# A change to a kernel

A Trainium2 kernel in raw Bass. Each change is traced through the code before it is run; then its result is given, and at the end why.

## The inputs

From the reference program:

~~~python
kernel_name = 'mk_seq_postln_d1_jaxref_r2_e5f0d8'
~~~

The reference program's inputs, by name, type and shape:

~~~text
L0_attn_x: float32 [2, 4096, 512]
L0_attn_h_filter: float32 [4, 512]
L0_attn_g_filter: float32 [4, 512]
L0_attn_h_synth: float32 [4, 512]
L0_attn_g_synth: float32 [4, 512]
L0_attn_norm_gamma: float32 [512]
L0_attn_norm_beta: float32 [512]
L0_ffn_w_gate: int32 [1536, 512]
L0_ffn_w_up: int32 [1536, 512]
L0_ffn_w_down: int32 [512, 1536]
~~~

## The kernel

This version passes the check below. Parts that the changes do not touch are left out, as marked.

~~~python
from contextlib import ExitStack
import concourse.bass as bass
from concourse import mybir
P = 128
BATCHES, SEQ, C = 2, 4096, 512
HID = 1536
NC = C // P
NH = HID // P
TOK = 1024
PER_BATCH = SEQ // TOK
ITERS = BATCHES * PER_BATCH
BLK = 512
SUBS = TOK // P
DSUB = BLK // P
M1 = TOK // 2
M2 = TOK // 4
XW = TOK + 6
LW = M1 + 2
QW = M2 + 3
HEAD = 32
LN_EPS = 1e-5
ATTN_EPS = 1e-6
X1_SCALE = 2048.0
H_SCALE = 0.125
WSCALE = 1.0 / 127.0
PIECES = 12
PW = HID
# ... lines 28 to 30 left out
ALU = mybir.AluOpType
ACT = mybir.ActivationFunctionType
H0, G0, S0, T0 = 0, 4, 8, 12
S12, S01, S23, T12, T01, T23 = 16, 17, 18, 19, 20, 21
NCOEF = 22
NEXT, NOW, ANA = "next iteration", "this iteration", "analysis"
BESIDE = {
# ... lines 38 to 57 left out
    (1, 3): [(NEXT, "synth1a", 3)],
    (1, 5): [(NEXT, "synth1b", 3), (ANA, "band2", 0)],
    (1, 6): [(ANA, "band2", 1)],
    (1, 7): [(NEXT, "norm1", 0), (ANA, "band2", 2)],
    (1, 8): [(NEXT, "norm2", 0), (NEXT, "normq", 0), (NEXT, "norm1", 1), (ANA, "band2", 3), (ANA, "exp", 0)],
    (1, 9): [(NEXT, "normx", 0), (NEXT, "norm2", 1), (NEXT, "normq", 1), (NEXT, "norm1", 2)],
    (1, 10): [(NEXT, "norm3", 0), (NEXT, "normx", 1), (NEXT, "norm2", 2), (NEXT, "normq", 2),
              (NEXT, "norm1", 3), (ANA, "keys", 0)],
    (1, 11): [(NEXT, "norm3", 1), (NEXT, "normx", 2), (NEXT, "norm2", 3), (NEXT, "normq", 3)],
    (1, 12): [(NEXT, "norm3", 2), (NEXT, "normx", 3), (ANA, "turn", 0), (ANA, "turn", 1), (ANA, "turn", 2),
              (ANA, "turn", 3)],
    (1, 13): [(ANA, "kv", 0), (NEXT, "norm3", 3), (ANA, "blocks", 0)],
    (1, 14): [(NEXT, "norm1", 4)],
    (1, 15): [(NEXT, "norm1", 5)],
}
OPEN_A, OPEN_B = [("low1", 0)], [("low1", 1), ("band2", 0), ("band2", 1), ("band2", 2), ("band2", 3), ("exp", 0)]
CLOSE = [("keys", 0), ("turn", 0), ("turn", 1), ("turn", 2), ("turn", 3), ("kv", 0)]
FIRST_MIX = [("high1", 0), ("dens", 0), ("high1", 1), ("attend", 0)]
for _c in range(NC):
    FIRST_MIX += [("synth2", _c)] + ([("attend", _c + 1)] if _c + 1 < NC else []) + \
                 [("synth1a", _c), ("synth1b", _c)]
FIRST_NORM = []
for _s in range(7):
    FIRST_NORM += ([("norm3", _s - 3)] if 0 <= _s - 3 < 4 else []) + ([("normx", _s - 2)] if 0 <= _s - 2 < 4 else []) + \
                  ([("norm2", _s - 1), ("normq", _s - 1)] if 0 <= _s - 1 < 4 else []) + \
                  ([("norm1", _s)] if _s < 6 else [])
N_HIGH1, N_LOW1, N_BAND2, N_SYN2, N_SYN1, N_KEYS, N_BLOCKS = 8, 8, 7, 9, 10, 5, 5
AHEAD = PER_BATCH + 1
HEADS = C // HEAD
def mixer_ffn(nc, x_tok, x_chan, taps, gamma, beta, edge, weights, identity, block_mask, head_mask, head_spread,
              out):
    q_dram = nc.dram_tensor("q_scratch", [P, BATCHES, NC, SEQ // 4 + 3], F32, kind="Internal").ap()
    h2_dram = nc.dram_tensor("h2_scratch", [P, BATCHES, NC, SEQ // 4 + 3], F32, kind="Internal").ap()
    with ExitStack() as ctx:
        def sb(name, shape, dt=F32):
            return ctx.enter_context(nc.sbuf_tensor(name, shape, dt))
        def sem(name):
            return ctx.enter_context(nc.semaphore(name))
        w16 = sb("w16", [P, PIECES * PW], F16)
        coef = sb("coef", [P, NC, NCOEF])
# ... lines 98 to 100 left out
        ident = sb("ident", [P, P])
# ... lines 102 to 105 left out
        xa = sb("xa", [P, NC, XW])
        l1 = sb("l1", [P, NC, LW])
        l2 = sb("l2", [P, NC, M2])
        h2 = sb("h2", [P, NC, M2])
        keys = sb("keys", [P, NC, M2])
# ... lines 111 to 141 left out
        h_f = sb("h_f", [P, 2, BLK])
# ... lines 143 to 145 left out
        ps_gu = [[ctx.enter_context(nc.psum_tensor(f"ps_{n}{k}", [P, BLK], F32)) for n in ("gate", "up")]
                 for k in range(2)]
        ps_d = [ctx.enter_context(nc.psum_tensor(f"ps_down{k}", [P, C], F32)) for k in range(2)]
        ps_x = ctx.enter_context(nc.psum_tensor("ps_x", [P, 512], F32))
        ps_y = ctx.enter_context(nc.psum_tensor("ps_y", [P, 512], F32))
        ld_const, zero_pads = sem("ld_const"), sem("zero_pads")
        ld_w = [sem(f"ld_w{n}") for n in range(3)]
        ld_xa = [sem(f"ld_xa{c}") for c in range(NC)]
        ld_xb, ld_q, ld_h2 = sem("ld_xb"), sem("ld_q"), sem("ld_h2")
        ld_xt = [sem(f"ld_xt{n}") for n in range(4)]
        st_q, st_h2 = sem("st_q"), sem("st_h2")
        st_out = [sem(f"st_out{t}") for t in range(DSUB)]
        set_dve, set_pool, coef_ready, w_cast = sem("set_dve"), sem("set_pool"), sem("coef_ready"), sem("w_cast")
        sums_zero = sem("sums_zero")
        l1_first, band2_first, low1_step, band2_step = (sem("l1_first"), sem("band2_first"), sem("low1_step"),
                                                        sem("band2_step"))
        exp_done, keys_step, turned, turn_out = sem("exp_done"), sem("keys_step"), sem("turned"), sem("turn_out")
        kv_ready, kv_added, blocks_step = sem("kv_ready"), sem("kv_added"), sem("blocks_step")
        h1_first, low_first, high1_step = sem("h1_first"), sem("low_first"), sem("high1_step")
        den_ready, den_step, qk_ready, rden_out, att_done = (sem("den_ready"), sem("den_step"), sem("qk_ready"),
                                                             sem("rden_out"), sem("att_done"))
        syn2_step, syn1_step = sem("syn2_step"), sem("syn1_step")
        s_ready, s_stats, s_mv, s_centred = sem("s_ready"), sem("s_stats"), sem("s_mv"), sem("s_centred")
        var1_eps, rstd1, x_beta = sem("var1_eps"), sem("rstd1"), sem("x_beta")
        r_ready, nmean2, r_squares, var2, rstd2, shift2 = (sem("r_ready"), sem("nmean2"), sem("r_squares"),
                                                           sem("var2"), sem("rstd2"), sem("shift2"))
        x1_ready, x1_turned, x1_hi_ready, x1_lo_ready = (sem("x1_ready"), sem("x1_turned"), sem("x1_hi_ready"),
                                                         sem("x1_lo_ready"))
        gu_ready, silu_done, h_mul, hi_done, lo_done = (sem("gu_ready"), sem("silu_done"), sem("h_mul"),
                                                        sem("hi_done"), sem("lo_done"))
        d_ready, z_done, nmean3, z_squares = sem("d_ready"), sem("z_done"), sem("nmean3"), sem("z_squares")
        var3, rstd3, shift3, out_done = sem("var3"), sem("rstd3"), sem("shift3"), sem("out_done")
        def hold(eng, semaphore, value):
            eng.wait_ge(semaphore, value)
            eng.nop(nofuse=True)
        def before(steps):
            def run(names, index, batch):
                for name, n in names:
                    if name in steps:
                        steps[name](index, batch, n)
            return run
        def first(index):
            return isinstance(index, int) and index == 0
        def iterations(eng, body):
            with eng.Fori(0, 2) as i:
                body(i, 0, True, False)
            body(2, 0, True, True)
            body(3, 0, False, True)
            with eng.Fori(PER_BATCH, ITERS - 1) as i:
                body(i, 1, False, False)
            body(ITERS - 1, 1, False, True)
        def beside(b, k, i, batch, analysis, last, steps):
            for which, name, n in BESIDE.get((b, k), []):
                if name not in steps:
                    continue
                if which is NOW:
                    steps[name](i, batch, n)
                elif which is NEXT and not (last and batch == 1):
                    steps[name](i + 1, batch + (1 if last and not analysis else 0), n)
                elif which is ANA and analysis and (name != "blocks" or last):
                    steps[name](i + AHEAD, 1, n)
        block = ctx.enter_context(nc.Block())
        @block.sync
        def _(sp):
            def load_xa(a, c):
                sp.dma_start(xa[:, c, :], x_chan[:, bass.ds(a, 1), c, :]).then_inc(ld_xa[c], 16)
            def low1(a, batch, p):
                if isinstance(a, int) and a == ITERS - 1:
                    return
                hold(sp, low1_step, (2 * a + p) * N_LOW1 + 6)
                load_xa(a + 1, 2 * p)
                load_xa(a + 1, 2 * p + 1)
            def keys_store(a, batch, _):
                at = (a - PER_BATCH * batch) * M2 + 1
                hold(sp, band2_step, (a + 1) * NC * N_BAND2)
                sp.dma_start(h2_dram[:, batch, :, bass.ds(at, M2)], h2[:, :, :]).then_inc(st_h2, 16)
                hold(sp, keys_step, (a + 1) * N_KEYS)
                sp.dma_start(q_dram[:, batch, :, bass.ds(at, M2)], keys[:, :, :]).then_inc(st_q, 16)
            def load_xb(j):
                sp.dma_start(xb[:, :, :], x_chan[:, bass.ds(j, 1), :, :].rearrange("p a c n -> p (a c) n")
                             ).then_inc(ld_xb, 16)
            def load_bands(j, batch):
                at = (j - PER_BATCH * batch) * M2
                hold(sp, st_q, 16 * PER_BATCH * (batch + 1))
                hold(sp, st_h2, 16 * PER_BATCH * (batch + 1))
                sp.dma_start(q_in[:, :, :], q_dram[:, batch, :, bass.ds(at, QW)]).then_inc(ld_q, 16)
                sp.dma_start(h2_in[:, :, :], h2_dram[:, batch, :, bass.ds(at, QW)]).then_inc(ld_h2, 16)
            def load_xt(j, t):
                sp.dma_start(xt[:, t % 4, :], x_tok[bass.ds(j * TOK + t * P, P), :]).then_inc(ld_xt[t % 4], 16)
            def after_norm2(j, batch, t):
                if isinstance(j, int) and j == ITERS - 1 and t >= 4:
                    return
                hold(sp, r_ready, SUBS * j + t + 1)
                load_xt(j + (t + 4) // SUBS, (t + 4) % SUBS)
            def load_weights(a):
                for n in range(3):
                    if not first(a):
                        hold(sp, w_cast, 3 * a)
                    sp.dma_start(stage[:, n * PW:(n + 1) * PW], weights[:, bass.ds((a * 3 + n) * PW, PW)]
                                 ).then_inc(ld_w[n], 16)
            steps = {"low1": low1, "keys": keys_store, "norm2": after_norm2}
            run = before(steps)
            for c in range(NC):
                load_xa(0, c)
            for dst, src in ((coef[:, :, 0:16], taps), (edge_sb[:, :], edge), (ident[:, :], identity),
                             (mask[:, :], block_mask), (head_of[:, :, :], head_mask),
                             (spread[:, :, :], head_spread), (gamma_b[:, :], gamma), (beta_b[:, :], beta)):
                sp.dma_start(dst, src).then_inc(ld_const, 16)
            hold(sp, set_dve, 1)
            for dram in (q_dram, h2_dram):
                for at, width in ((0, 1), (SEQ // 4 + 1, 2)):
                    sp.dma_start(dram[:, :, :, at:at + width], zeros[:, 0:8 * width].rearrange(
                        "p (b c w) -> p b c w", b=BATCHES, c=NC), allow_slow_non_contiguous=True
                        ).then_inc(zero_pads, 16)
            load_xb(0)
            run(OPEN_A, 0, 0)
            load_weights(0)
            run(OPEN_B, 0, 0)
            def analysis(a):
                run(OPEN_A, a, 0)
                load_weights(a)
                run(CLOSE, a - 1, 0)
                run(OPEN_B, a, 0)
            analysis(1)
            with sp.Fori(2, PER_BATCH) as a:
                analysis(a)
            run(OPEN_A, PER_BATCH, 1)
            run(CLOSE, PER_BATCH - 1, 0)
            hold(sp, zero_pads, 64)
            load_bands(0, 0)
            for t in range(4):
                load_xt(0, t)
            run(OPEN_B + CLOSE, PER_BATCH, 1)
            run(FIRST_NORM, 0, 0)
            def body(i, batch, analysis, last):
                more = not (last and batch == 1)
                for b in range(2):
                    for k in range(NH + DSUB):
                        if (b, k) == (0, 0) and more:
                            hold(sp, syn1_step, N_SYN1 * NC * (i + 1))
                            load_xb(i + 1)
                            load_bands(i + 1, batch + (1 if last and not analysis else 0))
                        beside(b, k, i, batch, analysis, last, steps)
                        if k >= NH:
                            t = k - NH
                            B = 2 * i + b
                            hold(sp, out_done, DSUB * B + t + 1)
                            sp.dma_start(out[bass.ds(B * BLK + t * P, P), :], z[:, t, :]).then_inc(st_out[t], 16)
            iterations(sp, body)
            for t in range(DSUB):
                hold(sp, st_out[t], 16 * (2 * ITERS + 1))
        @block.tensor
        def _(pe):
            def turn(a, batch, c):
# ... lines 300 to 311 left out
                for n, src in enumerate((keys[:, c, 0:P], keys[:, c, P:2 * P], l2[:, c, 0:P], l2[:, c, P:2 * P])):
                    mm = pe.transpose(bank[:, n * P:(n + 1) * P], src, ident[:, :])
                mm.then_inc(turned, 1)
            def kv(a, batch, _):
                pe.wait_ge(turn_out, NC * (a + 1))
                for c in range(NC):
                    for n in range(2):
                        mm = pe.matmul(ps_x[:, c * P:(c + 1) * P], kvt[:, c, n * P:(n + 1) * P],
                                       kvt[:, c, (2 + n) * P:(3 + n) * P], start=(n == 0), stop=(n == 1))
                mm.then_inc(kv_ready, 1)
            def dens(j, batch, _):
                pe.wait_ge(ld_q, 16 * (j + 1))
                pe.wait_ge(blocks_step, N_BLOCKS * (batch + 1))
                if first(j):
                    pe.wait_ge(turn_out, NC * AHEAD)
                else:
                    pe.wait_ge(x1_lo_ready, SUBS * j)
                for c in range(NC):
                    mm = pe.matmul(ps_y[0:HEADS, 0:QW], z_heads[:, c, :], q_in[:, c, :], start=(c == 0),
                                   stop=(c == NC - 1))
                mm.then_inc(den_ready, 1)
            def attend(j, batch, c):
                if c == 0:
                    pe.wait_ge(den_step, 2 * (j + 1))
                    if first(j):
                        pe.wait_ge(kv_added, AHEAD)
                    else:
                        pe.wait_ge(s_centred, SUBS * j)
                else:
                    pe.wait_ge(att_done, NC * j + c)
                pe.matmul(ps_y[:, 0:QW], spread[:, c, :], den[:, :], start=True, stop=True)
                pe.matmul(ps_x[:, 0:QW], kv_blocks[:, c, :], q_in[:, c, :], start=True, stop=True
                          ).then_inc(qk_ready, 1)
            def norm1(j, batch, t):
                if t == 0:
                    pe.wait_ge(syn1_step, N_SYN1 * NC * (j + 1))
                    pe.wait_ge(att_done, NC * (j + 1))
                else:
                    pe.wait_ge(s_centred, SUBS * j + t)
                if t == 4 and batch == 0:
                    pe.wait_ge(kv_added, j + AHEAD)
                for c in range(NC):
                    mm = pe.transpose(ps_x[:, c * P:(c + 1) * P], s_chan[:, c, t * P:(t + 1) * P], ident[:, :])
                mm.then_inc(s_ready, 1)
            def norm3(j, batch, t):
                s = SUBS * j + t
                pe.wait_ge(x1_ready, s + 1)
                if t == 0:
                    pe.wait_ge(att_done, NC * (j + 1))
                else:
                    pe.wait_ge(x1_lo_ready, s)
                if t == 3 and batch == 0:
                    pe.wait_ge(turn_out, NC * (j + AHEAD))
                for c in range(NC):
                    mm = pe.transpose(ps_y[:, c * P:(c + 1) * P], x1[:, t, c * P:(c + 1) * P], ident[:, :])
                mm.then_inc(x1_turned, 1)
            steps = {"turn": turn, "kv": kv, "dens": dens, "attend": attend, "norm1": norm1, "norm3": norm3}
            def gate_up(B, b, k):
                if k == 0:
                    pe.wait_ge(x1_hi_ready, DSUB * (B + 1))
                    pe.wait_ge(x1_lo_ready, DSUB * (B + 1))
                pe.wait_ge(h_mul, NH * B + k + 1)
                for g in range(2):
                    for c in range(NC):
                        w = w16[:, (g * NC + c) * PW + k * P:(g * NC + c) * PW + (k + 1) * P]
                        pe.matmul(ps_gu[k % 2][g][:, :], w, x1_hi[:, b, c, :], start=(c == 0), stop=False)
                        mm = pe.matmul(ps_gu[k % 2][g][:, :], w, x1_lo[:, b, c, :], start=False, stop=(c == NC - 1))
                mm.then_inc(gu_ready, 1)
            def down(B, t):
                pe.wait_ge(z_done, DSUB * B + t + 1)
                for k in range(NH):
                    if t == 0 and k >= NH - 3:
                        pe.wait_ge(hi_done, NH * B + k + 1)
                        pe.wait_ge(lo_done, NH * B + k + 1)
                    elif t == 0 and k == 0:
                        pe.wait_ge(hi_done, NH * B + NH - 3)
                        pe.wait_ge(lo_done, NH * B + NH - 3)
                    w = w16[:, 2 * NC * PW + k * C:2 * NC * PW + (k + 1) * C]
                    pe.matmul(ps_d[t % 2][:, :], h_hi[:, k, t * P:(t + 1) * P], w, start=(k == 0), stop=False)
                    mm = pe.matmul(ps_d[t % 2][:, :], h_lo[:, k, t * P:(t + 1) * P], w, start=False,
                                   stop=(k == NH - 1))
                mm.then_inc(d_ready, 1)
            def body(i, batch, analysis, last):
                for b in range(2):
                    for k in range(NH):
                        gate_up(2 * i + b, b, k)
                        beside(b, k, i, batch, analysis, last, steps)
                    for t in range(DSUB):
                        beside(b, NH + t, i, batch, analysis, last, steps)
                        down(2 * i + b, t)
            pe.wait_ge(ld_const, 128)
            run = before(steps)
            run(CLOSE, 0, 0)
            with pe.Fori(1, PER_BATCH) as a:
                run(CLOSE, a, 0)
            run(CLOSE, PER_BATCH, 1)
            run(FIRST_MIX + FIRST_NORM, 0, 0)
            pe.wait_ge(w_cast, PIECES)
            iterations(pe, body)
        @block.scalar
        def _(act):
            def first_tap(dst, src, c, tap, done):
                nc.scalar.activation(dst, src, ACT.Copy, scale=coef[:, c, tap:tap + 1]).then_inc(done, 1)
            def low1(a, batch, p):
                for c in (2 * p, 2 * p + 1):
                    act.wait_ge(ld_xa[c], 16 * (a + 1))
                    if c == 0 and not first(a):
                        act.wait_ge(band2_step, NC * N_BAND2 * a)
                    first_tap(l1[:, c, :], xa[:, c, 0:2 * LW - 1:2], c, H0, l1_first)
            def band2(a, batch, c):
                act.wait_ge(low1_step, (2 * a + c // 2 + 1) * N_LOW1)
                if c == 0 and not first(a):
                    act.wait_ge(keys_step, N_KEYS * a)
                    act.wait_ge(turned, NC * a)
                    act.wait_ge(st_h2, 16 * a)
                first_tap(l2[:, c, :], l1[:, c, 0:2 * M2 - 1:2], c, H0, band2_first)
                first_tap(h2[:, c, :], l1[:, c, 0:2 * M2 - 1:2], c, G0, band2_first)
            def exp(a, batch, _):
                act.wait_ge(band2_step, NC * N_BAND2 * (a + 1))
                nc.scalar.activation(keys[:, :, :], keys[:, :, :], ACT.Exp).then_inc(exp_done, 1)
            def turn(a, batch, c):
                act.wait_ge(turned, NC * a + c + 1)
                if c == 0:
                    if batch == 1 and not (isinstance(a, int) and a == PER_BATCH):
                        act.wait_ge(syn1_step, N_SYN1 * NC * (a - PER_BATCH + 1))
                    if not first(a):
                        act.wait_ge(kv_ready, a)
                nc.scalar.activation(kvt[:, c, :], (ps_x, ps_y)[c % 2][:, :], ACT.Copy).then_inc(turn_out, 1)
            def high1(j, batch, p):
                if p == 0:
                    act.wait_ge(ld_xb, 16 * (j + 1))
                    if not first(j):
                        act.wait_ge(syn1_step, N_SYN1 * NC * j)
                    if first(j):
                        act.wait_ge(kv_ready, AHEAD)
                    elif batch == 0 or isinstance(j, int):
                        act.wait_ge(kv_ready, j + PER_BATCH)
                for c in (2 * p, 2 * p + 1):
                    first_tap(h1[:, c, :], xb[:, c, 0:2 * LW - 1:2], c, G0, h1_first)
            def synth2(j, batch, c):
                if c == 0:
                    act.wait_ge(ld_h2, 16 * (j + 1))
                if not (isinstance(j, int) and NC * j + c < 2):
                    act.wait_ge(syn1_step, N_SYN1 * (NC * j + c - 1))
                u = M2 + 1
                first_tap(low[:, c % 2, 0:2 * u - 1:2], h2_in[:, c, 0:u], c, T01, low_first)
                first_tap(low[:, c % 2, 1:2 * u:2], h2_in[:, c, 0:u], c, T0, low_first)
            def attend(j, batch, c):
                act.wait_ge(qk_ready, NC * j + c + 1)
                if not (isinstance(j, int) and NC * j + c < 2):
                    act.wait_ge(syn2_step, N_SYN2 * (NC * j + c - 1))
                nc.scalar.activation(att[:, c % 2, :], ps_y[:, 0:QW], ACT.Copy).then_inc(rden_out, 1)
            def normq(j, batch, t):
                act.wait_ge(nmean2, SUBS * j + t + 1)
                nc.scalar.activation(junk[:, :], x1[:, t, :], ACT.Square, bias=rs2[:, t, 1:2],
                                     accum_out=rs2[:, t, 2:3]).then_inc(r_squares, 1)
            def normx(j, batch, t):
                act.wait_ge(shift2, SUBS * j + t + 1)
                act.wait_ge(r_squares, SUBS * j + t + 1)
                nc.scalar.activation(x1[:, t, :], x1[:, t, :], ACT.Identity, bias=rs2[:, t, 5:6],
                                     scale=rs2[:, t, 4:5]).then_inc(x1_ready, 1)
            def norm3(j, batch, t):
                act.wait_ge(x1_turned, SUBS * j + t + 1)
                nc.scalar.activation(x1_hi[:, t // DSUB, :, (t % DSUB) * P:(t % DSUB + 1) * P],
                                     ps_y[:, :].rearrange("p (c n) -> p c n", c=NC), ACT.Copy
                                     ).then_inc(x1_hi_ready, 1)
            early = {"low1": low1, "band2": band2, "high1": high1, "attend": attend, "synth2": synth2,
                     "norm3": norm3}
            late = {"exp": exp, "turn": turn, "normq": normq, "normx": normx}
            def cast_weights(a):
                for n in range(3):
                    act.wait_ge(ld_w[n], 16 * (a + 1))
                    nc.scalar.activation(w16[:, bass.ds((a * 3 + n) * PW, PW)], stage[:, n * PW:(n + 1) * PW],
                                         ACT.Copy).then_inc(w_cast, 1)
            def analysis(a):
                run(OPEN_A, a, 0)
                run(CLOSE, a - 1, 0)
                run(OPEN_B, a, 0)
                cast_weights(a)
            act.wait_ge(coef_ready, 6)
            run = before({**early, **late})
            run(OPEN_A + OPEN_B, 0, 0)
            cast_weights(0)
            analysis(1)
            with act.Fori(2, PER_BATCH) as a:
                analysis(a)
            run(OPEN_A, PER_BATCH, 1)
            run(CLOSE, PER_BATCH - 1, 0)
            run(OPEN_B + CLOSE, PER_BATCH, 1)
            run(FIRST_MIX + FIRST_NORM, 0, 0)
            def normalise(B, t):
                act.wait_ge(shift3, DSUB * B + t + 1)
                nc.scalar.activation(z[:, t, :], z[:, t, :], ACT.Identity, bias=rs3[:, t, 5:6],
                                     scale=rs3[:, t, 4:5]).then_inc(out_done, 1)
            def body(i, batch, analysis, last):
                for b in range(2):
                    B = 2 * i + b
                    for k in range(NH):
                        act.wait_ge(gu_ready, NH * B + k + 1)
                        nc.scalar.activation(gate_s[:, k % 2, :], ps_gu[k % 2][0][:, :], ACT.Silu,
                                             scale=WSCALE / X1_SCALE).then_inc(silu_done, 1)
                        beside(b, k, i, batch, analysis, last, early)
                        act.wait_ge(h_mul, NH * B + k + 3)
                        nc.scalar.activation(h_hi[:, k, :], h_f[:, k % 2, :], ACT.Copy).then_inc(hi_done, 1)
                        beside(b, k, i, batch, analysis, last, late)
                    for t in range(DSUB):
                        beside(b, NH + t, i, batch, analysis, last, early)
                        if t > 0:
                            normalise(B, t - 1)
                        beside(b, NH + t, i, batch, analysis, last, late)
                        act.wait_ge(nmean3, DSUB * B + t + 1)
                        nc.scalar.activation(junk[:, :], z[:, t, :], ACT.Square, bias=rs3[:, t, 1:2],
                                             accum_out=rs3[:, t, 2:3]).then_inc(z_squares, 1)
                    normalise(B, DSUB - 1)
            iterations(act, body)
        @block.gpsimd
        def _(pool):
            nc.gpsimd.memset(minus_half[:], -0.5).then_inc(set_pool, 1)
            nc.gpsimd.memset(eps1[:], LN_EPS).then_inc(set_pool, 1)
            nc.gpsimd.memset(minus_part[:], -1.0 / C).then_inc(set_pool, 1)
            pool.wait_ge(set_pool, 3)
            pool.wait_ge(ld_const, 128)
            def norm1(j, batch, t):
                s = SUBS * j + t
                pool.wait_ge(s_mv, s + 1)
                nc.gpsimd.tensor_tensor(rs1[:, t, 0:1], mv1[:, t, 1:2], eps1[:, :], ALU.add).then_inc(var1_eps, 1)
                pool.wait_ge(var1_eps, s + 1)
                nc.gpsimd.tensor_tensor(rs1[:, t, 1:2], rs1[:, t, 0:1], minus_half[:, :], ALU.pow
                                        ).then_inc(rstd1, 1)
            def xbeta(j, batch, t):
                pool.wait_ge(ld_xt[t % 4], 16 * (2 * j + t // 4 + 1))
                nc.gpsimd.tensor_tensor(xt[:, t % 4, :], xt[:, t % 4, :], beta_b[:, :], ALU.add
                                        ).then_inc(x_beta, 1)
            def norm1_and_x(j, batch, t):
                xbeta(j, batch, t)
                norm1(j, batch, t)
            def norm2(j, batch, t):
                pool.wait_ge(r_ready, SUBS * j + t + 1)
                nc.gpsimd.tensor_tensor(rs2[:, t, 1:2], rs2[:, t, 0:1], minus_part[:, :], ALU.mult
                                        ).then_inc(nmean2, 1)
            def scale_and_shift(rs, n, squares, eps, shrink, var, rstd, shift):
                hold(pool, squares, n)
                nc.gpsimd.tensor_scalar(rs[:, 3:4], rs[:, 2:3], shrink / C, eps * shrink, ALU.mult, ALU.add
                                        ).then_inc(var, 1)
                pool.wait_ge(var, n)
                nc.gpsimd.tensor_tensor(rs[:, 4:5], rs[:, 3:4], minus_half[:, :], ALU.pow).then_inc(rstd, 1)
                pool.wait_ge(rstd, n)
                nc.gpsimd.tensor_tensor(rs[:, 5:6], rs[:, 1:2], rs[:, 4:5], ALU.mult).then_inc(shift, 1)
            def normq(j, batch, t):
                scale_and_shift(rs2[:, t, :], SUBS * j + t + 1, r_squares, LN_EPS, X1_SCALE ** -2,
                                var2, rstd2, shift2)
            steps = {"norm1": norm1_and_x, "norm2": norm2, "normq": normq}
            before(steps)(FIRST_NORM, 0, 0)
            def body(i, batch, analysis, last):
                for b in range(2):
                    for k in range(NH + DSUB):
                        beside(b, k, i, batch, analysis, last, steps)
                        if k >= NH:
                            t = k - NH
                            n = DSUB * (2 * i + b) + t + 1
                            pool.wait_ge(z_done, n + 2)
                            nc.gpsimd.tensor_tensor(rs3[:, t, 1:2], rs3[:, t, 0:1], minus_part[:, :], ALU.mult
                                                    ).then_inc(nmean3, 1)
                            scale_and_shift(rs3[:, t, :], n, z_squares, LN_EPS * X1_SCALE ** 2, 1.0,
                                            var3, rstd3, shift3)
            iterations(pool, body)
        @block.vector
        def _(dve):
            V = nc.vector
            V.memset(zeros[:], 0.0).then_inc(set_dve, 1)
            V.memset(kv_sum[:], 0.0).then_inc(h_mul, 2)
            V.memset(z_sum[:], 0.0).then_inc(z_done, 2)
            dve.wait_ge(ld_const, 128)
            for dst, a, b in ((S12, S0 + 1, S0 + 2), (S01, S0, S0 + 1), (S23, S0 + 2, S0 + 3),
                              (T12, T0 + 1, T0 + 2), (T01, T0, T0 + 1), (T23, T0 + 2, T0 + 3)):
                V.tensor_tensor(coef[:, :, dst:dst + 1], coef[:, :, a:a + 1], coef[:, :, b:b + 1], ALU.add
                                ).then_inc(coef_ready, 1)
            dve.wait_ge(coef_ready, 6)
            for t in range(DSUB):
                V.memset(z[:, t, 0:1], 0.0).then_inc(st_out[t], 16)
            def tap(acc, src, c, n, add=None):
                return V.scalar_tensor_tensor(out=acc, in0=src, scalar=coef[:, c, n:n + 1],
                                              in1=acc if add is None else add, op0=ALU.mult, op1=ALU.add)
            def edges(band, j):
                return V.tensor_tensor(band[:, 0:LW:LW - 1], band[:, 0:LW:LW - 1],
                                       edge_sb[:, bass.ds(2 * j, 2)], ALU.mult)
            def pair_taps(dst, src, p, g, j, first_done, step, base):
                for k in range(1, 4):
                    for u in range(2):
                        c = 2 * p + u
                        if k == 1:
                            dve.wait_ge(first_done, NC * j + c + 1)
                        else:
                            dve.wait_ge(step, base + 2 * (k - 2) + u + 1)
                        tap(dst[:, c, :], src[:, c, k:k + 2 * LW - 1:2], c, g + k).then_inc(step, 1)
                for u in range(2):
                    dve.wait_ge(step, base + 5 + u)
                    edges(dst[:, 2 * p + u, :], j).then_inc(step, 1)
            def low1(a, batch, p):
                pair_taps(l1, xa, p, H0, a, l1_first, low1_step, (2 * a + p) * N_LOW1)
            def band2(a, batch, c):
                n = (NC * a + c) * N_BAND2
                dve.wait_ge(low1_step, (2 * a + c // 2 + 1) * N_LOW1)
                dve.wait_ge(band2_first, 2 * (NC * a + c + 1))
                for k in range(1, 4):
                    for which, (band, g) in enumerate(((l2, H0), (h2, G0))):
                        if k > 1:
                            dve.wait_ge(band2_step, n + 2 * (k - 1) + which - 1)
                        tap(band[:, c, :], l1[:, c, k:k + 2 * M2 - 1:2], c, g + k).then_inc(band2_step, 1)
                dve.wait_ge(band2_step, n + 5)
                if c == 0 and not first(a):
                    dve.wait_ge(turned, NC * a)
                    dve.wait_ge(st_q, 16 * a)
                V.tensor_scalar(keys[:, c, :], l2[:, c, :], 0.0, None, ALU.min).then_inc(band2_step, 1)
            def keys_sum(a, batch, _):
                dve.wait_ge(exp_done, a + 1)
                for c in range(NC):
                    V.scalar_tensor_tensor(out=keys[:, c, :], in0=l2[:, c, :], scalar=0.0, in1=keys[:, c, :],
                                           op0=ALU.max, op1=ALU.add, accum_out=z_part[:, c:c + 1]
                                           ).then_inc(keys_step, 1)
                dve.wait_ge(keys_step, N_KEYS * a + NC)
                V.tensor_tensor(z_sum[:, :], z_sum[:, :], z_part[:, :], ALU.add).then_inc(keys_step, 1)
            def kv(a, batch, _):
                dve.wait_ge(kv_ready, a + 1)
                V.tensor_tensor(kv_sum[:, :], ps_x[:, :], kv_sum[:, :], ALU.add).then_inc(kv_added, 1)
            def blocks(a, batch, _):
                dve.wait_ge(kv_added, PER_BATCH * (batch + 1))
                V.tensor_tensor(kv_blocks[:, :, :], kv_sum[:, :].rearrange("p (c n) -> p c n", c=NC),
                                mask[:, None, :].to_broadcast([P, NC, P]), ALU.mult).then_inc(blocks_step, 1)
                dve.wait_ge(keys_step, N_KEYS * PER_BATCH * (batch + 1))
                for c in range(NC):
                    V.tensor_scalar(z_heads[:, c, :], head_of[:, c, :], z_sum[:, c:c + 1], None, ALU.mult
                                    ).then_inc(blocks_step, 1)
            def high1(j, batch, p):
                pair_taps(h1, xb, p, G0, j, h1_first, high1_step, (2 * j + p) * N_HIGH1)
            def dens(j, batch, _):
                dve.wait_ge(den_ready, j + 1)
                V.tensor_scalar(den[:, :], ps_y[0:HEADS, 0:QW], ATTN_EPS, None, ALU.add).then_inc(den_step, 1)
                dve.wait_ge(den_step, 2 * j + 1)
                V.reciprocal(den[:, :], den[:, :]).then_inc(den_step, 1)
            def attend(j, batch, c):
                dve.wait_ge(rden_out, NC * j + c + 1)
                V.tensor_tensor(att[:, c % 2, :], ps_x[:, 0:QW], att[:, c % 2, :], ALU.mult).then_inc(att_done, 1)
            def synth2(j, batch, c):
                n = (NC * j + c) * N_SYN2
# ... lines 657 to 675 left out
                dve.wait_ge(syn2_step, n + 8)
                edges(low[:, c % 2, :], j).then_inc(syn2_step, 1)
            def synth1a(j, batch, c):
                n = (NC * j + c) * N_SYN1
# ... lines 680 to 706 left out
            def aggregate(dst, src, stats, value):
                hold(dve, stats, value)
                return V.bn_aggr(dst, src)
            def norm1(j, batch, t):
                s = SUBS * j + t
                dve.wait_ge(s_ready, s + 1)
                V.bn_stats(st1[:, t, :], ps_x[:, :]).then_inc(s_stats, 1)
                aggregate(mv1[:, t, :], st1[:, t, :], s_stats, s + 1).then_inc(s_mv, 1)
                dve.wait_ge(s_mv, s + 1)
                V.scalar_tensor_tensor(out=x1[:, t, :], in0=ps_x[:, :], scalar=mv1[:, t, 0:1],
                                       in1=gamma_b[:, :], op0=ALU.subtract, op1=ALU.mult).then_inc(s_centred, 1)
            def norm2(j, batch, t):
                s = SUBS * j + t
                dve.wait_ge(s_centred, s + 1)
                dve.wait_ge(x_beta, s + 1)
                dve.wait_ge(rstd1, s + 1)
                V.scalar_tensor_tensor(out=x1[:, t, :], in0=x1[:, t, :], scalar=rs1[:, t, 1:2],
                                       in1=xt[:, t % 4, :], op0=ALU.mult, op1=ALU.add,
                                       accum_out=rs2[:, t, 0:1]).then_inc(r_ready, 1)
            def norm3(j, batch, t):
                dve.wait_ge(x1_hi_ready, SUBS * j + t + 1)
                cols = slice((t % DSUB) * P, (t % DSUB + 1) * P)
                V.tensor_tensor(x1_lo[:, t // DSUB, :, cols], ps_y[:, :].rearrange("p (c n) -> p c n", c=NC),
                                x1_hi[:, t // DSUB, :, cols], ALU.subtract).then_inc(x1_lo_ready, 1)
            steps = {"low1": low1, "band2": band2, "keys": keys_sum, "kv": kv, "blocks": blocks, "high1": high1,
                     "dens": dens, "attend": attend, "synth2": synth2, "synth1a": synth1a, "synth1b": synth1b,
                     "norm1": norm1, "norm2": norm2, "norm3": norm3}
            run = before(steps)
            def analysis(a):
                run(OPEN_A, a, 0)
                run(CLOSE, a - 1, 0)
                run(OPEN_B, a, 0)
            run(OPEN_A + OPEN_B, 0, 0)
            analysis(1)
            with dve.Fori(2, PER_BATCH) as a:
                analysis(a)
            run(OPEN_A, PER_BATCH, 1)
            run(CLOSE, PER_BATCH - 1, 0)
            blocks(PER_BATCH - 1, 0, 0)
            dve.wait_ge(blocks_step, N_BLOCKS)
            V.memset(kv_sum[:], 0.0).then_inc(sums_zero, 1)
            V.memset(z_sum[:], 0.0).then_inc(sums_zero, 1)
            dve.wait_ge(sums_zero, 2)
            run(OPEN_B + CLOSE, PER_BATCH, 1)
            run(FIRST_MIX + FIRST_NORM, 0, 0)
            def body(i, batch, analysis, last):
                for b in range(2):
                    B = 2 * i + b
                    for k in range(NH):
                        n = NH * B + k
                        dve.wait_ge(silu_done, n + 1)
                        V.scalar_tensor_tensor(out=h_f[:, k % 2, :], in0=ps_gu[k % 2][1][:, :],
                                               scalar=WSCALE * H_SCALE / X1_SCALE, in1=gate_s[:, k % 2, :],
                                               op0=ALU.mult, op1=ALU.mult).then_inc(h_mul, 1)
                        beside(b, k, i, batch, analysis, last, steps)
                        dve.wait_ge(hi_done, n + 1)
                        V.tensor_tensor(h_lo[:, k, :], h_f[:, k % 2, :], h_hi[:, k, :], ALU.subtract
                                        ).then_inc(lo_done, 1)
                    for t in range(DSUB):
                        n = DSUB * B + t
                        beside(b, NH + t, i, batch, analysis, last, steps)
                        dve.wait_ge(d_ready, n + 1)
                        dve.wait_ge(st_out[t], 16 * (B + 1))
                        V.scalar_tensor_tensor(out=z[:, t, :], in0=ps_d[t % 2][:, :],
                                               scalar=WSCALE * X1_SCALE / H_SCALE, in1=x1[:, b * DSUB + t, :],
                                               op0=ALU.mult, op1=ALU.add, accum_out=rs3[:, t, 0:1]
                                               ).then_inc(z_done, 1)
            iterations(dve, body)
def kernel(L0_attn_x, L0_attn_h_filter, L0_attn_g_filter, L0_attn_h_synth, L0_attn_g_synth,
# ... lines 776 to 804 left out
    for name, a in (("x_tok", x.reshape(BATCHES * SEQ, C)), ("x_chan", x_chan), ("taps", taps), ("gamma", gamma), ("beta", beta),
# ... lines 806 to 808 left out
        args.append(nc.dram_tensor(name, a.shape, mybir.dt.from_np(a.dtype), kind="ExternalInput").ap())
    out = nc.dram_tensor("out", (BATCHES * SEQ, C), F32, kind="ExternalOutput").ap()
# ... lines 811 to 814 left out
~~~

## The check

Each version is built for the chip and then run in the instruction-level simulator with its race detector on. The run must end, and the outputs must be finite and agree with the reference within bounds. A version can fail by a data race, a semaphore race, a deadlock, NaN or inf, wrong values, a read of memory that it has not written, or a refusal by the build. The simulator fills memory that was never written with NaN and refuses most reads of bytes that still belong to an earlier tile.

## Change 1, to the kernel above

~~~diff
--- before.py
+++ after.py
@@ -70,8 +70,11 @@
     (1, 14): [(NEXT, "norm1", 4)],
     (1, 15): [(NEXT, "norm1", 5)],
 }
-OPEN_A, OPEN_B = [("low1", 0)], [("low1", 1), ("band2", 0), ("band2", 1), ("band2", 2), ("band2", 3), ("exp", 0)]
+OPEN_A = [("low1", 0), ("conv1", 0)]
 CLOSE = [("keys", 0), ("turn", 0), ("turn", 1), ("turn", 2), ("turn", 3), ("kv", 0)]
+OPEN_B = [("low1", 1), ("band2", 0), ("band2", 1), ("conv2", 2), ("conv2", 3), ("cast", 0)]
+KV_ADD = [("kv_add", 0)]
+OPEN_C = [("band2", 2), ("band2", 3), ("exp", 0)]
 FIRST_MIX = [("high1", 0), ("dens", 0), ("high1", 1), ("attend", 0)]
 for _c in range(NC):
     FIRST_MIX += [("synth2", _c)] + ([("attend", _c + 1)] if _c + 1 < NC else []) + \
@@ -161,6 +164,7 @@
                                                         sem("band2_step"))
         exp_done, keys_step, turned, turn_out = sem("exp_done"), sem("keys_step"), sem("turned"), sem("turn_out")
         kv_ready, kv_added, blocks_step = sem("kv_ready"), sem("kv_added"), sem("blocks_step")
+        diag_ready, conv1_ready, conv2_ready = sem("diag_ready"), sem("conv1_ready"), sem("conv2_ready")
         h1_first, low_first, high1_step = sem("h1_first"), sem("low_first"), sem("high1_step")
         den_ready, den_step, qk_ready, rden_out, att_done = (sem("den_ready"), sem("den_step"), sem("qk_ready"),
                                                              sem("rden_out"), sem("att_done"))
@@ -184,6 +188,8 @@
                     if name in steps:
                         steps[name](index, batch, n)
             return run
+        def diag(n):
+            return z[:, n // 4, (n % 4) * P:(n % 4 + 1) * P]
         def first(index):
             return isinstance(index, int) and index == 0
         def iterations(eng, body):
@@ -260,12 +266,12 @@
             load_xb(0)
             run(OPEN_A, 0, 0)
             load_weights(0)
-            run(OPEN_B, 0, 0)
+            run(OPEN_B + OPEN_C, 0, 0)
             def analysis(a):
                 run(OPEN_A, a, 0)
                 load_weights(a)
                 run(CLOSE, a - 1, 0)
-                run(OPEN_B, a, 0)
+                run(OPEN_B + OPEN_C, a, 0)
             analysis(1)
             with sp.Fori(2, PER_BATCH) as a:
                 analysis(a)
@@ -275,7 +281,7 @@
             load_bands(0, 0)
             for t in range(4):
                 load_xt(0, t)
-            run(OPEN_B + CLOSE, PER_BATCH, 1)
+            run(OPEN_B + OPEN_C + CLOSE, PER_BATCH, 1)
             run(FIRST_NORM, 0, 0)
             def body(i, batch, analysis, last):
                 more = not (last and batch == 1)
@@ -399,11 +405,35 @@
                     for t in range(DSUB):
                         beside(b, NH + t, i, batch, analysis, last, steps)
                         down(2 * i + b, t)
+            def conv1(a, batch, _):
+                half = LW // 2
+                for c in (2, 3):
+                    pe.wait_ge(ld_xa[c], 16 * (a + 1))
+                    for n in range(2):
+                        for k in range(4):
+                            at = 2 * n * half + k
+                            mm = pe.matmul(ps_gu[c - 2][n][:, 0:half], diag(8 * (c - 2) + k),
+                                           xa[:, c, at:at + 2 * half - 1:2], start=(k == 0), stop=(k == 3))
+                    mm.then_inc(conv1_ready, 1)
+            def conv2(a, batch, c):
+                pe.wait_ge(low1_step, (2 * a + 2) * N_LOW1)
+                for g in range(2):
+                    for k in range(4):
+                        mm = pe.matmul(ps_d[c - 2][:, g * M2:(g + 1) * M2], diag(8 * (c - 2) + 4 * g + k),
+                                       l1[:, c, k:k + 2 * M2 - 1:2], start=(k == 0), stop=(k == 3))
+                mm.then_inc(conv2_ready, 1)
+            def analysis(a, batch=0):
+                run(OPEN_A, a, batch)
+                run(CLOSE, a - 1, 0)
+                run(OPEN_B, a, batch)
             pe.wait_ge(ld_const, 128)
-            run = before(steps)
-            run(CLOSE, 0, 0)
-            with pe.Fori(1, PER_BATCH) as a:
-                run(CLOSE, a, 0)
+            pe.wait_ge(diag_ready, 16)
+            run = before({**steps, "conv1": conv1, "conv2": conv2})
+            run(OPEN_A + OPEN_B, 0, 0)
+            analysis(1)
+            with pe.Fori(2, PER_BATCH) as a:
+                analysis(a)
+            analysis(PER_BATCH, 1)
             run(CLOSE, PER_BATCH, 1)
             run(FIRST_MIX + FIRST_NORM, 0, 0)
             pe.wait_ge(w_cast, PIECES)
@@ -478,26 +508,43 @@
             early = {"low1": low1, "band2": band2, "high1": high1, "attend": attend, "synth2": synth2,
                      "norm3": norm3}
             late = {"exp": exp, "turn": turn, "normq": normq, "normx": normx}
-            def cast_weights(a):
+            def low1_out(a, batch, p):
+                if p == 0:
+                    low1(a, batch, p)
+                    return
+                half = LW // 2
+                for c in (2, 3):
+                    act.wait_ge(conv1_ready, 2 * a + c - 1)
+                    nc.scalar.activation(l1[:, c, 0:half], ps_gu[c - 2][0][:, 0:half], ACT.Copy)
+                    nc.scalar.activation(l1[:, c, half:LW], ps_gu[c - 2][1][:, 0:half], ACT.Copy
+                                         ).then_inc(l1_first, 1)
+            def band2_out(a, batch, c):
+                if c < 2:
+                    band2(a, batch, c)
+                    return
+                act.wait_ge(conv2_ready, 2 * a + c - 1)
+                for g, band in enumerate((l2, h2)):
+                    nc.scalar.activation(band[:, c, :], ps_d[c - 2][:, g * M2:(g + 1) * M2], ACT.Copy
+                                         ).then_inc(band2_first, 1)
+            def cast_weights(a, batch, _):
+                if isinstance(a, int) and a == PER_BATCH:
+                    return
                 for n in range(3):
                     act.wait_ge(ld_w[n], 16 * (a + 1))
                     nc.scalar.activation(w16[:, bass.ds((a * 3 + n) * PW, PW)], stage[:, n * PW:(n + 1) * PW],
                                          ACT.Copy).then_inc(w_cast, 1)
-            def analysis(a):
-                run(OPEN_A, a, 0)
+            def analysis(a, batch=0):
+                run(OPEN_A, a, batch)
                 run(CLOSE, a - 1, 0)
-                run(OPEN_B, a, 0)
-                cast_weights(a)
+                run(OPEN_B + OPEN_C, a, batch)
             act.wait_ge(coef_ready, 6)
-            run = before({**early, **late})
-            run(OPEN_A + OPEN_B, 0, 0)
-            cast_weights(0)
+            run = before({**early, **late, "low1": low1_out, "band2": band2_out, "cast": cast_weights})
+            run(OPEN_A + OPEN_B + OPEN_C, 0, 0)
             analysis(1)
             with act.Fori(2, PER_BATCH) as a:
                 analysis(a)
-            run(OPEN_A, PER_BATCH, 1)
-            run(CLOSE, PER_BATCH - 1, 0)
-            run(OPEN_B + CLOSE, PER_BATCH, 1)
+            analysis(PER_BATCH, 1)
+            run(CLOSE, PER_BATCH, 1)
             run(FIRST_MIX + FIRST_NORM, 0, 0)
             def normalise(B, t):
                 act.wait_ge(shift3, DSUB * B + t + 1)
@@ -531,6 +578,10 @@
             nc.gpsimd.memset(minus_part[:], -1.0 / C).then_inc(set_pool, 1)
             pool.wait_ge(set_pool, 3)
             pool.wait_ge(ld_const, 128)
+            for n in range(16):
+                c = 2 + n // 8
+                nc.gpsimd.tensor_tensor(diag(n), ident[:, :], coef[:, c, n % 8:n % 8 + 1].to_broadcast([P, P]), ALU.mult
+                                        ).then_inc(diag_ready, 1)
             def norm1(j, batch, t):
                 s = SUBS * j + t
                 pool.wait_ge(s_mv, s + 1)
@@ -731,23 +782,39 @@
             steps = {"low1": low1, "band2": band2, "keys": keys_sum, "kv": kv, "blocks": blocks, "high1": high1,
                      "dens": dens, "attend": attend, "synth2": synth2, "synth1a": synth1a, "synth1b": synth1b,
                      "norm1": norm1, "norm2": norm2, "norm3": norm3}
-            run = before(steps)
-            def analysis(a):
-                run(OPEN_A, a, 0)
+            def low1_edges(a, batch, p):
+                if p == 0:
+                    low1(a, batch, p)
+                    return
+                for c in (2, 3):
+                    dve.wait_ge(l1_first, NC * a + c + 1)
+                    edges(l1[:, c, :], a).then_inc(low1_step, N_LOW1 // 2)
+            def band2_min(a, batch, c):
+                if c < 2:
+                    band2(a, batch, c)
+                    return
+                dve.wait_ge(band2_first, 2 * (NC * a + c + 1))
+                V.tensor_scalar(keys[:, c, :], l2[:, c, :], 0.0, None, ALU.min).then_inc(band2_step, N_BAND2)
+            run = before({**{name: steps[name] for name in steps if name != "kv"}, "low1": low1_edges,
+                          "band2": band2_min, "kv_add": kv})
+            def analysis(a, batch=0):
+                run(OPEN_A, a, batch)
                 run(CLOSE, a - 1, 0)
-                run(OPEN_B, a, 0)
-            run(OPEN_A + OPEN_B, 0, 0)
+                run(OPEN_B, a, batch)
+                run(KV_ADD, a - 1, 0)
+            run(OPEN_A + OPEN_B + OPEN_C, 0, 0)
             analysis(1)
+            run(OPEN_C, 1, 0)
             with dve.Fori(2, PER_BATCH) as a:
                 analysis(a)
-            run(OPEN_A, PER_BATCH, 1)
-            run(CLOSE, PER_BATCH - 1, 0)
+                run(OPEN_C, a, 0)
+            analysis(PER_BATCH, 1)
             blocks(PER_BATCH - 1, 0, 0)
             dve.wait_ge(blocks_step, N_BLOCKS)
             V.memset(kv_sum[:], 0.0).then_inc(sums_zero, 1)
             V.memset(z_sum[:], 0.0).then_inc(sums_zero, 1)
             dve.wait_ge(sums_zero, 2)
-            run(OPEN_B + CLOSE, PER_BATCH, 1)
+            run(OPEN_C + CLOSE + KV_ADD, PER_BATCH, 1)
             run(FIRST_MIX + FIRST_NORM, 0, 0)
             def body(i, batch, analysis, last):
                 for b in range(2):
~~~

### Trace

**Step 1. The hunks in order.**
- Lists: `OPEN_A` gains `conv1`; `OPEN_B` gains `conv2` and `cast`; `KV_ADD` and `OPEN_C` are new.
- Semaphores: `diag_ready`, `conv1_ready`, `conv2_ready`.
- `diag(n)` names 16 blocks of 128 columns inside `z`.
- SP: runs `OPEN_B + OPEN_C` where `OPEN_B` stood.
- PE: `conv1` (xa to `ps_gu`), `conv2` (l1 to `ps_d`), a new analysis order, and a wait on `diag_ready` for 16.
- ACT: `low1_out`, `band2_out`, and the cast moved before `OPEN_C`.
- Pool: 16 `tensor_tensor` writes of `diag(n)` from `ident` and `coef`.
- DVE: `low1_edges`, `band2_min`, and `kv` renamed `kv_add` and run after `OPEN_B`.

**Step 2. Shapes and operands.** `half` = 514 // 2 = 257. The largest `at` is 2*257 + 3 = 517, and 517 + 513 = 1030 = `XW`, so the last read is in bounds. An output of 257 fp32 fits a 2 KiB bank. In `conv2` two groups of 256 columns share `ps_d[c - 2]`. The second `start` clears the bank's written-bits, but group 0 already has all four matmuls by then. The Trainium skill says that only bits are cleared, not data, so group 0 survives. Pool touches only SBUF operands. These places close.

**Step 3. Counts.** `l1_first` per a: two from `low1` plus one for each of c = 2, 3, so 4 = `NC`. `band2_first`: 8 as before. `low1_step` for p = 1: 4 + 4 = 8, and SP's hold for +6 is met at +8. `band2_step`: `N_BAND2` = 7 in one increment. At a = 0, 1 and 4 `conv1_ready` reaches 2a + 1 for c = 2 and 2a + 2 for c = 3, matching `2 * a + c - 1`. The counts agree with the later main-loop bodies, which use the old step tables.

**Step 4. Can PE's new order deadlock?** For a = 1, PE waits for `ld_xa[2]` at 32. SP issues that load in `low1(0, 0, 1)`, after `low1_step` reaches 14. DVE reaches 16 once ACT has copied `conv1(0)`. ACT's `turn(0)` then follows PE's `conv1(1)`, and that PE step waits only for the load. DVE's `band2(1, 0)` needs `turned` at 4, which PE gives before `conv2(1)`. `conv2(1)` needs `low1_step` at 32, which `low1_edges` supplies before that `band2`. SP's `load_weights(1)` needs `w_cast` at 3, from the cast in ACT's first `OPEN_B`. No cycle appears. At a = 4 the cast returns early, as the old code omitted it.

**Step 5. Reuse of `ps_gu`, `ps_d` and `l1`.** `conv1(a+1)` waits for a load issued after `low1_step` of iteration a, which follows ACT's reads through `l1_first`. `conv2(a+1)` waits for `low1_step` at (2a+4)*8, which needs ACT's `low1_out(a+1)`, issued after `band2_out(a)` on a strict FIFO queue. ACT overwrites `l1[:, 2]` only after `band2_out(a)` has waited for `conv2_ready`. The first-half copy in `low1_out` carries no increment, while `edges` reads column 0. ACT's queue is strict FIFO by the Trainium skill, and the second copy carries the increment; this is a small residual doubt, not a certain fault.

**Step 6. The later `kv_add`.** PE's next `turn` writes `ps_x`. Its waits are in omitted lines (partly left out: turn), so nothing is concluded there. `blocks(3, 0, 0)` waits for `kv_added` at 4, and `analysis(4, 1)` supplies the addition for index 3, so that count closes.

**Step 7. Who else writes `z` at the start?** Pool writes `diag(n)` = `z[:, n // 4, (n % 4) * P:...]`. For n = 0, 4, 8, 12 the columns are 0 to 127 of rows 0, 1, 2, 3. The DVE block still holds `V.memset(z[:, t, 0:1], 0.0).then_inc(st_out[t], 16)` for t = 0 to 3. Hence `z[:, 0, 0]`, `z[:, 1, 0]`, `z[:, 2, 0]` and `z[:, 3, 0]` are each written by both engines.

Does any wait order the two? Pool before the writes: `set_pool` at 3 (its own memsets) and `ld_const` at 128 (DMAs). DVE before the memset: `ld_const` at 128 and `coef_ready` at 6 (its own adds). Pool does not wait for `coef_ready`, `set_dve` or `st_out`. DVE does not wait for `diag_ready` or `set_pool`. Both engines are released by the same `ld_const`, and neither write happens before the other. The engines are independent processors joined only by semaphores, as the architecture page of the Trainium skill states. This is an unordered write against a write.

**Step 8. Could PE's wait hide it?** PE waits `ld_const` at 128 and `diag_ready` at 16. Neither includes the DVE memset, so PE's read of `diag(0)` in `conv1(0)` is also unordered with it by that wait. Before that read `conv1(0)` additionally waits only for `ld_xa[2]`. The old code had no reader or writer of `z` this early apart from that memset, so the conflict is new. If the memset lands second, element [0, 0] of `diag(0)` becomes zero, and tap 0 of the first channel of block 2 is lost. The same holds for `diag(4)`, `diag(8)` and `diag(12)`. If Pool lands second the values are right, yet the accesses remain unordered.

**Step 9. Other uses of coef and z.** Pool reads `coef` columns 0 to 7 loaded by `taps`. DVE writes only columns 16 to 21, so the bytes do not meet. The main loop's first write of `z` waits for `d_ready`, behind PE's whole analysis, so the late overwrite of diagonals is ordered.

**Step 10. Weighing.** The overlap of Pool's diagonal writes with DVE's four memsets of `z` column 0 is unordered on every schedule and occurs in the prologue, before any output exists. Wrong values would be a consequence of only one ordering. The forecast is a data race on `z`.

Verdict before the run: it fails with a data race (chance of passing: 4 in 100).

### Result

The version failed with a data race.

~~~text
RaceCondition: Single-core race (core 0)
WRITE(z) without proper synchronization with prior op WRITE(z) which is Pool instruction #9, but this WRITE is only synchronized with Pool instructions through #4.
Prior Instruction I-6923 :  PL TensorTensor wait:S[ld_const]>=128 out=[dt.float32@z_set:[[2048, 128], [1, 128]]] in=[dt.float32@ident_set:[[128, 128], [1, 128]], dt.float32@coef_set+44:[[88, 128], [0, 128]]] op=AluOpType.mult  update:S[diag_ready]++1
Current Instruction I-8070 : DVE Memset out=[dt.float32@z_set:[[2048, 128], [1, 1]]] mode=Const constant=0  update:S[st_out0]+=16
~~~

## Trying a fix

Step 7 found it: the Pool instruction #9 of the message is `diag(0)`, waiting only for `ld_const` at 128, and the current DVE Memset raises `st_out0` by 16. All four rows clash. Pool must wait for each `st_out[t]` at 16 before its first diagonal.

~~~diff
--- before.py
+++ after.py
@@ -579,4 +579,6 @@
             pool.wait_ge(set_pool, 3)
             pool.wait_ge(ld_const, 128)
+            for t in range(DSUB):
+                pool.wait_ge(st_out[t], 16)
             for n in range(16):
                 c = 2 + n // 8
~~~

Each memset now completes before any diagonal is written, so the diagonals survive and PE reads them after `diag_ready`. DVE reaches the memsets after its own coefficient sums, so no cycle arises. Output stores raise `st_out` only after Pool's later `shift3` work, so the new waits are safe. The remaining risk is a second fault: the left-out waits of `turn` against the later `kv_add`, or the copy in `low1_out` without an increment. The printed chains otherwise close. Chance of passing: 84 in 100.

The patched version passed the check.

The run confirms that the waits on `st_out[t]` end the race and cause no deadlock; it was not run on a chip. The patch cures the fault but gives up overlap between Pool's diagonals and DVE's coefficient sums. With the waits kept, the memsets could also move ahead of those sums. "before its first diagonal" is too strong: only `diag(0)`, `diag(4)`, `diag(8)` and `diag(12)` hold a memset's bytes, so the wait for `st_out[t]` need only come before `diag(4 * t)`.

## Why change 1 failed

By the Trainium skill's overview, engines meet only through semaphores, so program order on DVE says nothing about Pool. In the passing kernel nothing else touched `z` until DVE's own later writes, which protected the memsets; their use is the +16 for the first `dve.wait_ge(st_out[t], 16 * (B + 1))`. On a chip a late memset would zero element [0, 0] of a diagonal and drop a tap (not run).

The trace in hindsight. Step 7 decided it: it set the four column-0 memsets against rows 0 to 3 of the diagonals and looked for a wait between DVE and Pool.

Recounted, these hold: in step 2, 517 + 513 = 1030; in steps 3 and 4, `low1_step` 16 against a hold of 14, `conv2(1)` at 32 and `w_cast` at 3; in step 6, `kv_added` at 4.

Step 6 stopped at the left-out lines of `turn`. Step 5 left a doubt about the first-half copy in `low1_out`, which carries no increment. The patched version keeps that copy, the later `kv_add` and the new PE order and passes, so the checker accepts all three; for the chip, that pass settles nothing.

To carry over. When idle storage is lent to a new use, search for every existing read and write of it, including dummy writes made only to prime a semaphore. For each one on another engine that conflicts with a new access, find the wait that orders the two.
